# A change to a kernel

A Trainium2 kernel in raw Bass. Each change is traced through the code before it is run; then its result is given, and at the end why.

## The inputs

From the reference program:

~~~python
kernel_name = 'mk_early_fusion_d1_tok_img256_08f12c'
~~~

The reference program's inputs, by name, type and shape:

~~~text
x: float32 [8, 1, 224, 224]
txt: float32 [8, 77, 256]
L0_tok_W: float32 [256, 49]
L0_tok_b: float32 [256]
L0_tok_pos: float32 [1, 1024, 256]
L0_attn_Wq: float32 [256, 256]
L0_attn_bq: float32 [256]
L0_attn_Wk: float32 [256, 256]
L0_attn_bk: float32 [256]
L0_attn_Wv: float32 [256, 256]
L0_attn_bv: float32 [256]
L0_attn_Wo: float32 [256, 256]
L0_attn_bo: float32 [256]
L0_ffn_Wr: float32 [256, 8]
L0_ffn_br: float32 [8]
L0_ffn_W1: float32 [8, 256, 512]
L0_ffn_b1: float32 [8, 512]
L0_ffn_W2: float32 [8, 512, 256]
L0_ffn_b2: float32 [8, 256]
L0_ffn_gamma: float32 [256]
L0_ffn_beta: float32 [256]
~~~

## The kernel

This version passes the check below. Parts that the changes do not touch are left out, as marked.

~~~python
from contextlib import ExitStack
import concourse.bass as bass
from concourse import mybir
F32 = mybir.dt.float32
F32R = mybir.dt.float32r
U32 = mybir.dt.uint32
I32 = mybir.dt.int32
ALU = mybir.AluOpType
ACT = mybir.ActivationFunctionType
AX_X = mybir.AxisListType.X
AX_XY = mybir.AxisListType.XY
P = 128
NB = 8
IMG, PATCH = 224, 7
SIDE = IMG // PATCH
NIMG = SIDE * SIDE
PD = PATCH * PATCH
NTXT = 77
S = NIMG + NTXT
D = 256
DH = D // P
NE, F = 8, 512
FQ = F // P
TOPK = 2
NT = (S + P - 1) // P
TC = 3
NC = NT // TC
CW = TC * P
# ... lines 29 to 32 left out
VW = D + 4
# ... lines 34 to 37 left out
NIT = NIMG // P
NF = TOPK * FQ
NPG = 2 * SIDE // 4
GPI = SIDE // 4
def build(nc, x, txt, Wt, bt, pos, Wq, bq, Wk, bk, Wv, bv, Wo, bo, Wr, br, W1, b1, W2, b2, gamma, beta, out):
    with ExitStack() as ctx:
        def sb(name, shape, dt=F32, into=ctx):
            return into.enter_context(nc.sbuf_tensor(name, shape, dt))
        def sem(name):
            return ctx.enter_context(nc.semaphore(name))
        Z = sb("Z", [P, NB * NT, D])
        ident = sb("ident", [P, P])
        ones = sb("ones", [P, P])
        half_neg = sb("half_neg", [P, TC])
        rstd2 = sb("rstd2", [P, NB * NT])
        nmr2 = sb("nmr2", [P, NB * NT])
        bo_row = sb("bo_row", [P, D])
        acc = sb("acc", [P, NB, D])
        wr_sb = sb("wr_sb", [P, DH, NE])
        br_row = sb("br_row", [NB, NE])
        route_w = sb("route_w", [P, NB * TOPK])
        route_i = sb("route_i", [1, NB * TOPK], I32)
# ... lines 60 to 72 left out
        fold = sb("fold", [P, DH, VW], F32, wl)
        bcol = sb("bcol", [P, 3, DH], F32, wl)
        bbc = sb("bbc", [P, 2, DH, P], F32, wl)
        wt_sb = sb("wt_sb", [P, DH, PD], F32, wl)
        bt_row = sb("bt_row", [P, D], F32, wl)
# ... lines 78 to 91 left out
        v_bias = sb("v_bias", [P, VW], F32, ph)
        g_bias = sb("g_bias", [P, DH], F32, ph)
        posb = sb("posb", [P, NIT, D], F32, ph)
        wtT = sb("wtT", [PD, D], F32, ph)
# ... lines 96 to 107 left out
        smax = sb("smax", [P, TC, 6], F32, ph)
        mask = sb("mask", [P, NB * NT], F32, ph)
        q_zero = sb("q_zero", [P, 2], F32, ph)
# ... lines 111 to 124 stand in the diff
        w1_lo = sb("w1_lo", [P, TOPK, DH, F], F32R, ff)
        w2_hi = sb("w2_hi", [P, TOPK, FQ, D], F32R, ff)
        w2_lo = sb("w2_lo", [P, TOPK, FQ, D], F32R, ff)
        w1_raw = sb("w1_raw", [P, TOPK, DH, F], F32, ff)
        w2_raw = sb("w2_raw", [P, TOPK, FQ, D], F32, ff)
        b2_raw = sb("b2_raw", [P, TOPK, D], F32, ff)
        b1_sb = sb("b1_sb", [P, NB * TOPK * FQ], F32, ff)
        b1_cur = sb("b1_cur", [P, NF], F32, ff)
# ... lines 133 to 139 stand in the diff
        st3 = sb("st3", [P, TC, 6], F32, ff)
        mv3 = sb("mv3", [P, TC, 2], F32, ff)
        ve3 = sb("ve3", [P, TC], F32, ff)
        rs3 = sb("rs3", [P, TC], F32, ff)
        ff.close()
        ps = ctx.enter_context(nc.psum_tensor("ps", [P, 8, 512], F32))
# ... lines 146 to 153 stand in the diff
        ld_ffn = sem("ld_ffn")
        c_ident = sem("c_ident")
        c_zero = sem("c_zero")
# ... lines 157 to 160 left out
        su_bbc = sem("su_bbc")
        su_done = sem("su_done")
# ... lines 163 to 165 left out
        pt_even = sem("pt_even")
        pt_odd = sem("pt_odd")
        pst_ready = sem("pst_ready")
        h_ready = sem("h_ready")
        h_done = sem("h_done")
# ... lines 171 to 178 left out
        xt_lo = sem("xt_lo")
# ... lines 180 to 206 left out
        x2_done = sem("x2_done")
        acc_done = sem("acc_done")
        r_pe = sem("r_pe")
# ... lines 210 to 216 stand in the diff
        w1_hid = sem("w1_hid")
        w1_lod = sem("w1_lod")
        w2_hid = sem("w2_hid")
        w2_lod = sem("w2_lod")
        cur_done = sem("cur_done")
        b2_half = sem("b2_half")
        b2_done = sem("b2_done")
        z_back = sem("z_back")
        kept2 = sem("kept2")
        x2s_ready = sem("x2s_ready")
        zbeta = sem("zbeta")
        x2b_ready = sem("x2b_ready")
        xf_ready = sem("xf_ready")
        xf_hid = sem("xf_hid")
        xf_lod = sem("xf_lod")
# ... lines 232 to 235 left out
        y_ready = sem("y_ready")
        y_done = sem("y_done")
        st3_done = sem("st3_done")
        mv3_done = sem("mv3_done")
        ve3_done = sem("ve3_done")
        rs3_done = sem("rs3_done")
        nrm_done = sem("nrm_done")
        gam_done = sem("gam_done")
        out_ready = sem("out_ready")
        stored = [sem(f"stored{j}") for j in range(TC)]
        XB, Y0 = 4, 5
# ... lines 247 to 252 left out
        def width(c):
            return LASTW if c == NC - 1 else CW
        def nrows(c, j):
            return LASTR if c == NC - 1 and j == TC - 1 else P
        def nxt(b, c):
            return (b + 1, 0) if c == NC - 1 else (b, c + 1)
        def wait_apart(eng, counter, value):
            eng.wait_ge(counter, value)
            eng.sem_inc(waits_apart, 1)
        def z_at(t, r):
            return Z[0:r, bass.ds(t, 1), :].rearrange("p o d -> p (o d)")
        def v_at(V, b, t, r):
            return V[0:r, bass.ds((b % 2) * NT + t, 1), :].rearrange("p o d -> p (o d)")
        def patches(b, lo=0, n=NIMG):
            first = b * NT + NIT // 2
            return Z[0:PD, bass.ds(first, NIT // 2), :].rearrange("p t d -> p (t d)")[:, lo:lo + n]
# ... lines 269 to 275 left out
        def patch_views(g):
            src = ps[0:PD, g % 4, :].rearrange("p (j b i) -> p b i j", j=4, b=NB // 2)
            b0 = (g // GPI) * 4
            return [(patches(b0 + b).rearrange("p (i j) -> p i j", j=SIDE)[:, :, (g % GPI) * 4:(g % GPI) * 4 + 4],
                     src[:, b]) for b in range(4)]
        waits_apart = sem("waits_apart")
        block = ctx.enter_context(nc.Block())
        @block.sync
# ... lines 284 to 290 stand in the diff
            with nc.allow_non_contiguous_dma("three bias vectors laid on partitions, once"):
                for n, b_dram in enumerate((bq, bk, bv)):
                    sp.dma_start(bcol[:, n, :], b_dram.rearrange("(h p) -> p h", p=P)).then_inc(ld_w, 16)
            sp.dma_start(bt_row[:], bt.partition_broadcast(P)).then_inc(ld_w, 16)
            sp.dma_start(v_bias[:, D:D + 1], bq[0:1].partition_broadcast(P)).then_inc(ld_w, 16)
            sp.dma_start(v_bias[:, D + 1:D + 2], bk[0:1].partition_broadcast(P)).then_inc(ld_w, 16)
            sp.dma_start(posb[:], pos[0].rearrange("(t p) d -> p t d", p=P)).then_inc(ld_w, 16)
            sp.dma_start(Z[0:NTXT, :, :].rearrange("p (b t) d -> p b t d", t=NT)[:, :, NT - 1, :],
                         txt.rearrange("b p d -> p b d")).then_inc(ld_txt, 16)
# ... lines 300 to 327 stand in the diff
                    r = nrows(c, j)
                    sp.wait_ge(out_ready, TC + b * NT + c * TC + j + 1)
                    sp.dma_start(out[bass.ds(b, 1), c * CW + j * P:c * CW + j * P + r, :].rearrange("o p d -> (o p) d"),
                                 ob[0:r, j, :]).then_inc(stored[j], 16)
            batches(sp, store)
            for j in range(TC):
                sp.wait_ge(stored[j], 16 * (1 + NB * NC))
        @block.gpsimd
        def _(pool):
            pool.memset(ones[:], 1.0).then_inc(c_zero, 1)
# ... lines 338 to 341 left out
            pool.memset(acc[:], 0.0).then_inc(c_zero, 1)
            for X in (xT_hi, xT_lo):
                for par in range(2):
                    pool.memset(X[:, par, :, S:SE].bitcast(F32), 0.0).then_inc(c_zero, 1)
# ... lines 346 to 351 stand in the diff
                pool.tensor_scalar(ve1[:], mv1[:, :, 1], EPS, None, ALU.add).then_inc(ve1_done, 1)
                pool.wait_ge(ve1_done, b * NC + c + 1)
                pool.tensor_tensor(rs1[:], ve1[:], half_neg[:], ALU.pow).then_inc(rs1_done, 1)
                for j in range(TC):
                    r = nrows(c, j)
                    wait_apart(pool, xn_ready, t + j + 1)
                    pool.tensor_tensor(z_at(t + j, r), z_at(t + j, r), bo_row[0:r, :], ALU.add).then_inc(zb_ready, 1)
            def ln2_sum(b, c, j):
# ... lines 360 to 363 left out
                pool.tensor_scalar(ve2[0:r, j:j + 1], mv2[0:r, j, 1:2], EPS, None, ALU.add).then_inc(ve2_done, 1)
# ... lines 365 to 368 left out
                pool.tensor_scalar(nm2[0:r, j:j + 1], mv2[0:r, j, 0:1], rs2[0:r, j:j + 1], -1.0,
                                   ALU.mult, ALU.mult).then_inc(nmr2_done, 1)
                pool.tensor_copy(rstd2[0:r, bass.ds(t, 1)], rs2[0:r, j:j + 1]).then_inc(kept2, 1)
                wait_apart(pool, nmr2_done, t + 1)
                pool.tensor_copy(nmr2[0:r, bass.ds(t, 1)], nm2[0:r, j:j + 1]).then_inc(kept2, 1)
# ... lines 374 to 404 left out
            pool.memset(rs3[:], 0.0).then_inc(out_ready, TC)
            add_beta(0, 0)
            make_x2b(0, 0)
            def ffn(b, c, has_next):
# ... lines 409 to 412 left out
                for j in range(TC):
                    r = nrows(c, j)
                    wait_apart(pool, mv3_done, t + j + 1)
                    pool.tensor_scalar(ve3[0:r, j:j + 1], mv3[0:r, j, 1:2], EPS, None, ALU.add).then_inc(ve3_done, 1)
                    pool.wait_ge(ve3_done, t + j + 1)
                    pool.tensor_tensor(rs3[0:r, j:j + 1], ve3[0:r, j:j + 1], half_neg[0:r, 0:1], ALU.pow
                                       ).then_inc(rs3_done, 1)
                    if more:
                        make_x2b(*nxt(b, c), [j])
                for j in range(TC):
                    r = nrows(c, j)
                    pool.wait_ge(gam_done, t + j + 1)
                    wait_apart(pool, stored[j], 16 * (b * NC + c + 1))
                    pool.tensor_tensor(ob[0:r, j, :], yb[0:r, j, :], z_at(t + j, r), ALU.add).then_inc(out_ready, 1)
# ... lines 427 to 433 stand in the diff
                for dst, src in patch_views(g):
                    ins = act.activation(dst, src, ACT.Copy)
                ins.then_inc(pt_odd, 1)
            def stage_patches(b, c):
                n = width(c) - NTXT if c == NC - 1 else CW
                act.activation(pst[:, 0:n], patches(b, c * CW, n), ACT.Copy).then_inc(pst_ready, 1)
            def split_xt(b, c, j, bank):
                r = nrows(c, j)
                act.wait_ge(xt_ready, b * NT + c * TC + j + 1)
                act.activation(xs_hi[:, :, j * P:j * P + r], xt_psum(bank, r), ACT.Copy).then_inc(xt_hi, 1)
            def split_v(b, c, j):
                r = nrows(c, j)
                wait_apart(act, v_f, b * NT + c * TC + j + 1)
                act.activation(v_at(V_hi, b, c * TC + j, r), vf[0:r, j % 2, 0:D], ACT.Copy).then_inc(v_hi, 1)
            def split_g(b, c):
                w = width(c)
                for h, bank in ((0, T2), (1, AUX)):
                    act.wait_ge(g_ready, DH * (b * NC + c) + h + 1)
                    act.activation(G_hi[:, h, 0:w], ps[:, bank, 0:w], ACT.Identity, bias=g_bias[:, h:h + 1]
                                   ).then_inc(g_hi, 1)
            def exp_tile(b, c, j):
                r = nrows(c, j)
                act.wait_ge(shift_done, b * NT + c * TC + j + 1)
# ... lines 457 to 476 stand in the diff
                more = has_next or c < NC - 1
                if has_next:
                    wait_apart(act, h_ready, (b + 1) * NIT + c * TC)
                    stage_patches(b + 1, c)
                for j in range(TC):
                    for u in range(NC):
                        act.wait_ge(t_ready, NC * (t + j) + u + 1)
                        act.activation(PT_hi[:, TC * u:TC * (u + 1), :].rearrange("p a b -> p (a b)"),
                                       ps[:, TB[u], 0:CW], ACT.Copy).then_inc(t_hi, 1)
# ... lines 486 to 499 left out
                            split_v(b + 1, c, 0)
                    if j == 2 and has_next:
# ... lines 502 to 515 stand in the diff
                    act.activation(w2_hi[:, k].rearrange("p a b -> p (a b)"), w2_raw[:, k].rearrange("p a b -> p (a b)"),
                                   ACT.Copy, scale=w_cur[:, k:k + 1]).then_inc(w2_hid, 1)
            def split_xf(b, c, h):
# ... lines 519 to 528 stand in the diff
                if c == 0:
                    act.wait_ge(cur_done, 2 * (b + 1))
                for f in range(NF):
                    act.wait_ge(f_ready, n + f + 1)
                    act.wait_ge(h_lod, n + f + 1)
                    act.activation(gel[:, f % 4, 0:w], ps[:, f % 4, 0:w], ACT.Gelu,
                                   bias=b1_cur[:, f:f + 1]).then_inc(gelu_done, 1)
# ... lines 536 to 541 left out
                if has_next or c < NC - 1:
                    split_xf(*nxt(b, c), 1)
# ... lines 544 to 550 stand in the diff
                for dst, src in patch_views(g):
                    ins = dve.tensor_copy(dst, src)
                ins.then_inc(pt_even, 1)
            step = [0]
            def link(ins):
                step[0] += 1
                ins.then_inc(su_v, 1)
# ... lines 558 to 568 stand in the diff
            dve.tensor_copy(wtT[:], ps[0:PD, 5, 0:D]).then_inc(su_wtt, 1)
            dve.wait_ge(su_pe, 3)
            a2 = "p h d -> p (h d)"
# ... lines 572 to 577 stand in the diff
            link(dve.tensor_copy(g_bias[:], ps[:, 5, 16:16 + DH]))
            link(dve.tensor_copy(WV_hi[:], fold[:]))
            link(dve.tensor_tensor(WV_lo[:], fold[:], WV_hi[:].bitcast(F32), ALU.subtract))
# ... lines 581 to 598 stand in the diff
                    if T < NIT:
                        wait_apart(dve, h_done, b * NIT + T + 1)
                    dve.bn_stats(st1[0:r, j, :], z_at(t + j, r)).then_inc(st1_done, 1)
                for j in range(TC):
                    r = nrows(c, j)
                    wait_apart(dve, st1_done, t + j + 1)
                    dve.bn_aggr(mv1[0:r, j, :], st1[0:r, j, :]).then_inc(mv1_done, 1)
            def normal1(b, c):
                t = b * NT + c * TC
                dve.wait_ge(rs1_done, b * NC + c + 1)
                for j in range(TC):
                    r = nrows(c, j)
                    dve.tensor_scalar(xn[0:r, j, :], z_at(t + j, r), mv1[0:r, j, 0:1], rs1[0:r, j:j + 1],
                                      ALU.subtract, ALU.mult).then_inc(xn_ready, 1)
            def low_xt(b, c, j, bank):
# ... lines 614 to 616 left out
                dve.tensor_tensor(xs_lo[:, :, s], xt_psum(bank, r), xs_hi[:, :, s].bitcast(F32), ALU.subtract
                                  ).then_inc(xt_lo, 1)
            def copy_xT(b, c):
                n = width(c)
                dve.wait_ge(xt_lo, b * NT + c * TC + TC)
# ... lines 622 to 624 left out
            def value_sum(b, c, j, bank):
                r = nrows(c, j)
                t = b * NT + c * TC + j
                used = 3 * (t if j == 0 else t - 1)
                if type(used) is not int or used > 0:
                    dve.wait_ge(v_info, used)
                dve.wait_ge(v_ready, t + 1)
                dve.tensor_tensor(vf[0:r, j % 2, :], ps[0:r, bank, 0:VW], v_bias[0:r, :], ALU.add).then_inc(v_f, 1)
# ... lines 633 to 674 left out
            def finish(b, c, j):
# ... lines 676 to 679 left out
                T = c * TC + j
                dve.wait_ge(x2_done, 2 + t - (T > 0))
                dve.wait_ge(o_ready, t + 1)
                dve.scalar_tensor_tensor(out=zs[0:r, T % 2, :], in0=ps[0:r, OB, 0:D], scalar=smax[0:r, j, 5:6],
                                         in1=z_at(t, r), op0=ALU.mult, op1=ALU.add).then_inc(o_done, 1)
                dve.wait_ge(o_done, t + 1)
                dve.bn_stats(st2[0:r, j, :], zs[0:r, T % 2, :]).then_inc(st2_done, 1)
                dve.tensor_copy(z_at(t, r), zs[0:r, T % 2, :]).then_inc(z_back, 1)
# ... lines 688 to 702 stand in the diff
            shift(0, 0, 0)
            def body(b, c, has_next):
                t = b * NT + c * TC
                more = has_next or c < NC - 1
                for j in range(TC):
                    invert_sum(b, c, j)
                    for u in range(NC):
                        dve.wait_ge(t_hi, NC * (t + j) + u + 1)
                        s = slice(TC * u, TC * (u + 1))
                        dve.tensor_tensor(PT_lo[:, s, :].rearrange("p a b -> p (a b)"), ps[:, TB[u], 0:CW],
                                          PT_hi[:, s, :].rearrange("p a b -> p (a b)").bitcast(F32), ALU.subtract
                                          ).then_inc(t_lo, 1)
                    mask_sum(b, c, j)
# ... lines 716 to 722 stand in the diff
                        finish(b, c, 0)
                        if has_next:
                            low_xt(b + 1, c, 0, AUX)
# ... lines 726 to 736 left out
                    if j == 2:
                        if more:
                            shift(*nxt(b, c), 0)
                        if has_next:
                            value_sum(b + 1, c, 1, T0)
                            value_sum(b + 1, c, 2, T1)
                            low_v(b + 1, c, 1)
# ... lines 744 to 749 stand in the diff
                ins.then_inc(r_v, 1)
                dve.wait_ge(r_v, rstep[0])
            sm = lambda i: small[:, i, :]
            dve.wait_ge(r_pe, 1)
            rlink(dve.tensor_scalar(meanT[:], ps[:, 0, 0:DH * NB].rearrange("p (h b) -> p h b", h=DH), 1.0 / S, None,
                                    ALU.mult))
            dve.wait_ge(r_pe, 2)
# ... lines 757 to 759 left out
            dve.wait_ge(r_a, 1)
            rlink(dve.reciprocal(small[:, 9, 3:4], small[:, 9, 1:2]))
            rlink(dve.tensor_scalar(sm(2), sm(1), small[:, 9, 3:4], None, ALU.mult))
            dve.wait_ge(r_pe, 3)
# ... lines 764 to 769 left out
            dve.wait_ge(r_a, 2)
# ... lines 771 to 775 left out
            dve.wait_ge(r_a, 3)
            rlink(dve.reciprocal(small[:, 11, 3:4], small[:, 11, 1:2]))
            rlink(dve.tensor_scalar(small[:, 14, 0:TOPK], small[:, 7, 0:TOPK], small[:, 11, 3:4], None, ALU.mult))
            for k in range(TOPK):
# ... lines 780 to 850 stand in the diff
                n = NF * (b * NC + c)
                w = width(c)
                more = has_next or c < NC - 1
                for f in range(NF + 1):
# ... lines 855 to 857 left out
                    if f:
                        g = f - 1
# ... lines 860 to 867 stand in the diff
                    low_xf(*nxt(b, c), 0)
                if c == NC - 1 and has_next:
                    take_cur(b + 1)
                    low_w1(b + 1)
                    dve.wait_ge(x2b_ready, NT * (b + 1))
# ... lines 873 to 883 left out
        def _(pe):
            pe.wait_ge(c_ident, 1)
            for g in range(NPG):
                if g % GPI == 0:
                    pe.wait_ge(im_act if g else im_dve, 1)
                if g >= 4:
                    pe.wait_ge(pt_odd if g % 2 else pt_even, (g - 4) // 2 + 1)
# ... lines 891 to 915 left out
            for hd in range(DH):
# ... lines 917 to 919 left out
                for he in range(DH):
                    pe.matmul(ps[:, 5, hd * 4 + 2:hd * 4 + 3], wq_sb[:, he, d], bcol[:, 1, he:he + 1],
                              start=(he == 0), stop=(he == DH - 1))
                for he in range(DH):
# ... lines 924 to 930 stand in the diff
                m = pe.matmul(ps[:, 4, D:D + 1], bbc[:, 0, he, :], bcol[:, 1, he:he + 1],
                              start=(he == 0), stop=(he == DH - 1))
            m.then_inc(su_pe, 1)
            pe.wait_ge(su_done, 1)
# ... lines 935 to 941 left out
            def embed(c, j, bank):
                m = pe.matmul(ps[:, bank, 0:D], pst[:, j * P:(j + 1) * P], wtT[:], start=True, stop=True)
                m.then_inc(h_ready, 1)
            def turn_xn(b, c, j, bank):
                r = nrows(c, j)
                pe.wait_ge(xn_ready, b * NT + c * TC + j + 1)
                for h in range(DH):
                    m = pe.transpose(ps[:, bank, h * P:h * P + r], xn[0:r, j, h * P:(h + 1) * P], ident[0:r, 0:r])
                m.then_inc(xt_ready, 1)
# ... lines 951 to 986 left out
            def attend(b, c, j):
# ... lines 988 to 994 left out
                for u in range(NC):
                    pe.wait_ge(t_lo, NC * t + u + 1)
                    for kt in range(u * TC, (u + 1) * TC):
                        kr = LASTR if kt == NT - 1 else P
                        for PT, V in ((PT_hi, V_hi), (PT_hi, V_lo), (PT_lo, V_hi)):
                            m = pe.matmul(ps[0:r, OB, 0:D], PT[0:kr, kt, 0:r], v_at(V, b, kt, kr),
# ... lines 1001 to 1018 stand in the diff
            scores_of(0, 0, 0)
            def body(b, c, has_next):
                t = b * NT + c * TC
                more = has_next or c < NC - 1
                pn = (b + 1) * NT + c * TC if has_next else NB * NT
                hn = (b + 1) * NIT + c * TC
                m = b * NC + c
                bn, cn = nxt(b, c)
# ... lines 1027 to 1033 stand in the diff
                    if c < NC - 1:
                        pe.wait_ge(t_lo, NC * t + 2)
                        embed(c, 2, T1)
# ... lines 1037 to 1040 left out
                if has_next:
                    pe.wait_ge(h_done, hn + 1)
# ... lines 1043 to 1057 left out
                    scores_of(bn, cn, 0)
                if has_next:
                    pe.wait_ge(t_lo, NC * (t + 2) + 1)
# ... lines 1061 to 1074 stand in the diff
            m.then_inc(r_pe, 1)
            pe.wait_ge(r_v, 6)
            pe.matmul(ps[0:NB, 2, 0:NE], ones[0:NB, 0:NB], small[:, 2, :], start=True, stop=True).then_inc(r_pe, 1)
# ... lines 1078 to 1093 stand in the diff
                t = b * NT + c * TC
# ... lines 1095 to 1104 stand in the diff
                          [[W[:, k, h, q * P:(q + 1) * P] for h in range(DH)] for W in (w1_hi, w1_lo)],
# ... lines 1106 to 1113 stand in the diff
                    i = 0
# ... lines 1115 to 1120 stand in the diff
                                            start=(i == 0), stop=(i == 3 * NF - 1))
                            i += 1
                    ins.then_inc(y_ready, 1)
                    if j == 0 and more:
                        pe.wait_ge(xf_lod, DH * (m + 1) + 1)
# ... lines 1126 to 1144 left out
~~~

## The check

Each version is built for the chip and then run in the instruction-level simulator with its race detector on. The run must end, and the outputs must be finite and agree with the reference within bounds. A version can fail by a data race, a semaphore race, a deadlock, NaN or inf, wrong values, a read of memory that it has not written, or a refusal by the build. The simulator fills memory that was never written with NaN and refuses most reads of bytes that still belong to an earlier tile.

## Change 1, to the kernel above

~~~diff
--- before.py
+++ after.py
@@ -111,14 +111,15 @@
         c_row = sb("c_row", [P, NB * NT], F32, ph)
         ph.close()
         ff = ExitStack()
+        x2s = sb("x2s", [P, TC, D], F32, ff)
+        xf_hi = sb("xf_hi", [P, DH, CW], F32R, ff)
+        xf_lo = sb("xf_lo", [P, DH, CW], F32R, ff)
         small = sb("small", [NB, 16, NE], F32, ff)
         top_i = sb("top_i", [NB, NE], U32, ff)
         diag_w = sb("diag_w", [NB, NB, TOPK], F32, ff)
         meanT = sb("meanT", [P, DH, NB], F32, ff)
         gamma_row = sb("gamma_row", [P, D], F32, ff)
         beta_row = sb("beta_row", [P, D], F32, ff)
-        xf_hi = sb("xf_hi", [P, DH, CW], F32R, ff)
-        xf_lo = sb("xf_lo", [P, DH, CW], F32R, ff)
         h_hi = sb("h_hi", [P, TOPK * FQ, CW], F32R, ff)
         h_lo = sb("h_lo", [P, TOPK * FQ, CW], F32R, ff)
         w1_hi = sb("w1_hi", [P, TOPK, DH, F], F32R, ff)
@@ -133,7 +134,6 @@
         w_cur = sb("w_cur", [P, TOPK], F32, ff)
         b2_sum = sb("b2_sum", [P, D], F32, ff)
         gel = sb("gel", [P, 4, CW], F32, ff)
-        x2s = sb("x2s", [P, TC, D], F32, ff)
         x2b = sb("x2b", [P, TC, D], F32, ff)
         yb = sb("yb", [P, TC, D], F32, ff)
         ob = sb("ob", [P, TC, D], F32, ff)
@@ -146,8 +146,12 @@
         scores = ps[:, 0:3, 0:SW]
         T0, T1, T2, AUX, OB = 3, 4, 5, 6, 7
         TB = (T0, T1, T2)
+        SB = (0, 1, 2)
+        def embed_psum(T):
+            return ps[:, (OB, 0, 1, 2)[T // 2 % 4], T % 2 * D:(T % 2 + 1) * D]
         ld_w = sem("ld_w")
-        ld_img = sem("ld_img")
+        ld_img = [sem(f"ld_img{g}") for g in range(2)]
+        posb_done = sem("posb_done")
         ld_txt = sem("ld_txt")
         ld_pos = sem("ld_pos")
         ld_rows = sem("ld_rows")
@@ -210,7 +214,7 @@
         r_v = sem("r_v")
         r_a = sem("r_a")
         r_idx = sem("r_idx")
-        w1_in = sem("w1_in")
+        w1_in = [sem(f"w1_in{k}") for k in range(TOPK)]
         w2_in = sem("w2_in")
         b1_in = sem("b1_in")
         b2_in = sem("b2_in")
@@ -284,7 +288,7 @@
         def _(sp):
             for g in range(2):
                 sp.dma_start(img[:, g, :], x[4 * g:4 * g + 4, 0].rearrange("b (i r) w -> (b i) (r w)", r=PATCH)
-                             ).then_inc(ld_img, 16)
+                             ).then_inc(ld_img[g], 16)
             for w_dram, w_sb in ((Wq, wq_sb), (Wk, wk_sb), (Wv, wv_sb), (Wo, wo_sb)):
                 sp.dma_start(w_sb[:], w_dram.rearrange("(h p) d -> p h d", p=P)).then_inc(ld_w, 16)
             sp.dma_start(wt_sb[:], Wt.rearrange("(h p) k -> p h k", p=P)).then_inc(ld_w, 16)
@@ -300,28 +304,32 @@
             sp.dma_start(bo_row[:], bo.partition_broadcast(P)).then_inc(ld_rows, 16)
             sp.dma_start(br_row[:], br.partition_broadcast(NB)).then_inc(ld_rows, 16)
             sp.dma_start(wr_sb[:], Wr.rearrange("(h p) e -> p h e", p=P)).then_inc(ld_rows, 16)
+            sp.wait_ge(x2s_ready, TC)
+            sp.dma_start(gamma_row[:], gamma.partition_broadcast(P)).then_inc(ld_ffn, 16)
+            sp.dma_start(beta_row[:], beta.partition_broadcast(P)).then_inc(ld_ffn, 16)
             sp.wait_ge(r_v, 16)
             sp.dma_start(route_i[:], top_i[:, 0:TOPK].bitcast(I32)).then_inc(r_idx, 16)
             sp.wait_ge(r_idx, 16)
             def load_experts(b):
-                for k in range(TOPK):
-                    e = sp.value_load(route_i[0:1, bass.ds(b * TOPK + k, 1)], min_val=0, max_val=NE - 1)
+                experts = [sp.value_load(route_i[0:1, bass.ds(b * TOPK + k, 1)], min_val=0, max_val=NE - 1)
+                           for k in range(TOPK)]
+                for k, e in enumerate(experts):
                     sp.dma_start(w1_raw[:, k], W1[bass.ds(e, 1)].rearrange("o (h p) f -> p (o h) f", p=P)
-                                 ).then_inc(w1_in, 16)
+                                 ).then_inc(w1_in[k], 16)
+                for k, e in enumerate(experts):
                     with nc.allow_non_contiguous_dma("an expert's bias laid on partitions"):
                         sp.dma_start(b1_sb[:, bass.ds((b * TOPK + k) * FQ, FQ)],
                                      b1[bass.ds(e, 1)].rearrange("o (q p) -> p (o q)", p=P)).then_inc(b1_in, 16)
+                    sp.dma_start(b2_raw[:, k], b2[bass.ds(e, 1)].rearrange("o d -> (o d)").partition_broadcast(P)
+                                 ).then_inc(b2_in, 16)
+                for k, e in enumerate(experts):
                     sp.dma_start(w2_raw[:, k], W2[bass.ds(e, 1)].rearrange("o (q p) d -> p (o q) d", p=P)
                                  ).then_inc(w2_in, 16)
-                    sp.dma_start(b2_raw[:, k], b2[bass.ds(e, 1)].rearrange("o d -> (o d)").partition_broadcast(P)
-                                 ).then_inc(b2_in, 16)
-            sp.dma_start(gamma_row[:], gamma.partition_broadcast(P)).then_inc(ld_ffn, 16)
-            sp.dma_start(beta_row[:], beta.partition_broadcast(P)).then_inc(ld_ffn, 16)
             load_experts(0)
             def store(b, c, has_next):
                 if c == 0 and has_next:
-                    sp.wait_ge(w1_lod, b + 1)
-                    sp.wait_ge(w2_lod, b + 1)
+                    sp.wait_ge(w1_lod, TOPK * (b + 1))
+                    sp.wait_ge(w2_lod, TOPK * (b + 1))
                     sp.wait_ge(b2_done, b + 1)
                     load_experts(b + 1)
                 for j in range(TC):
@@ -346,6 +354,14 @@
             pool.wait_ge(c_zero, 1)
             pool.affine_select(out=ident[:], in_=ones[:], compare_op=ALU.is_equal, fill=0.0, base=0,
                                pattern=[[-1, P]], channel_multiplier=1).then_inc(c_ident, 1)
+            pool.wait_ge(ld_w, 16 * 12)
+            for n, which in enumerate((0, 2)):
+                for h in range(DH):
+                    pool.tensor_scalar(bbc[:, n, h, :], ones[:], bcol[:, which, h:h + 1], None, ALU.mult
+                                       ).then_inc(su_bbc, 1)
+            pool.memset(fold[:], 0.0).then_inc(su_bbc, 1)
+            pool.tensor_tensor(posb[:], posb[:], bt_row[:].unsqueeze(1).to_broadcast([P, NIT, D]), ALU.add
+                               ).then_inc(posb_done, 1)
             def ln1_and_bo(b, c):
                 t = b * NT + c * TC
                 wait_apart(pool, mv1_done, t + TC)
@@ -427,7 +443,7 @@
             batches(pool, ffn)
         @block.scalar
         def _(act):
-            act.wait_ge(ld_img, 32)
+            act.wait_ge(ld_img[1], 16)
             act.activation(*image_views(1), ACT.Copy).then_inc(im_act, 1)
             for g in range(1, NPG, 2):
                 act.wait_ge(pt_ready, g + 1)
@@ -457,20 +473,17 @@
                 act.activation(probs[0:r, 0:S].rearrange("p (a b) -> p a b", b=SW), scores[0:r], ACT.Exp, bias=smax[0:r, j, 2:3], scale=SCALE,
                                accum_out=smax[0:r, j, 3:4]).then_inc(exp_done, 1)
             act.wait_ge(su_done, 1)
-            act.wait_ge(pt_even, NPG // 2)
-            act.wait_ge(pt_odd, NPG // 2)
             for c in range(NC):
                 if c:
-                    act.wait_ge(h_ready, c * TC)
-                stage_patches(0, c)
-                if c:
                     act.wait_ge(xt_copied, 2 * c)
-                for j, bank in ((0, AUX), (1, T0), (2, T1)):
+                for j, bank in enumerate(TB):
                     split_xt(0, c, j, bank)
                 for j in range(TC):
                     split_v(0, c, j)
             split_g(0, 0)
             act.wait_ge(c_zero, 9)
+            act.wait_ge(pt_even, NPG // 2)
+            act.wait_ge(pt_odd, NPG // 2)
             exp_tile(0, 0, 0)
             def body(b, c, has_next):
                 t = b * NT + c * TC
@@ -502,14 +515,11 @@
                         split_v(b + 1, c, 1)
                         split_v(b + 1, c, 2)
             batches(act, body)
-            for n, (need, dst, src, w) in enumerate(((4, 1, 0, NE), (12, 4, 3, NE), (17, 7, 6, TOPK))):
-                act.wait_ge(r_v, need)
-                act.activation(small[:, dst, 0:w], small[:, src, 0:w], ACT.Exp, bias=small[:, 9 + n, 0:1],
-                               accum_out=small[:, 9 + n, 1:2]).then_inc(r_a, 1)
             def split_w1(b):
-                act.wait_ge(w1_in, 16 * TOPK * (b + 1))
-                act.activation(w1_hi[:].rearrange("p a b c -> p (a b c)"), w1_raw[:].rearrange("p a b c -> p (a b c)"),
-                               ACT.Copy).then_inc(w1_hid, 1)
+                for k in range(TOPK):
+                    act.wait_ge(w1_in[k], 16 * (b + 1))
+                    act.activation(w1_hi[:, k].rearrange("p a b -> p (a b)"), w1_raw[:, k].rearrange("p a b -> p (a b)"),
+                                   ACT.Copy).then_inc(w1_hid, 1)
             def split_w2(b):
                 act.wait_ge(w2_in, 16 * TOPK * (b + 1))
                 for k in range(TOPK):
@@ -519,10 +529,14 @@
                 w = width(c)
                 act.wait_ge(xf_ready, DH * (b * NC + c) + h + 1)
                 act.activation(xf_hi[:, h, 0:w], ps[:, XB, 0:w], ACT.Copy).then_inc(xf_hid, 1)
-            act.wait_ge(r_v, 22)
             split_xf(0, 0, 0)
             split_xf(0, 0, 1)
+            for n, (need, dst, src, w) in enumerate(((4, 1, 0, NE), (12, 4, 3, NE), (17, 7, 6, TOPK))):
+                act.wait_ge(r_v, need)
+                act.activation(small[:, dst, 0:w], small[:, src, 0:w], ACT.Exp, bias=small[:, 9 + n, 0:1],
+                               accum_out=small[:, 9 + n, 1:2]).then_inc(r_a, 1)
             split_w1(0)
+            act.wait_ge(r_v, 22)
             def ffn(b, c, has_next):
                 n = NF * (b * NC + c)
                 w = width(c)
@@ -544,7 +558,7 @@
             batches(act, ffn)
         @block.vector
         def _(dve):
-            dve.wait_ge(ld_img, 32)
+            dve.wait_ge(ld_img[0], 16)
             dve.tensor_copy(*image_views(0)).then_inc(im_dve, 1)
             for g in range(0, NPG, 2):
                 dve.wait_ge(pt_ready, g + 1)
@@ -558,11 +572,6 @@
                 dve.wait_ge(su_v, step[0])
             dve.wait_ge(ld_w, 16 * 12)
             dve.wait_ge(c_zero, 9)
-            for n, which in enumerate((0, 2)):
-                for h in range(DH):
-                    ins = dve.tensor_scalar(bbc[:, n, h, :], ones[:], bcol[:, which, h:h + 1], None, ALU.mult)
-                    link(ins)
-            dve.memset(fold[:], 0.0).then_inc(su_bbc, 1)
             dve.wait_ge(su_pe, 1)
             dve.tensor_copy(woT[:].rearrange("p h d -> p (h d)"), ps[:, 4, :]).then_inc(su_wot, 1)
             dve.wait_ge(su_pe, 2)
@@ -572,6 +581,7 @@
             link(dve.tensor_copy(A_hi[:].rearrange(a2), ps[:, 6, :]))
             link(dve.tensor_tensor(A_lo[:].rearrange(a2), ps[:, 6, :], A_hi[:].rearrange(a2).bitcast(F32), ALU.subtract))
             dve.wait_ge(su_pe, 4)
+            dve.wait_ge(su_bbc, 5)
             link(dve.tensor_copy(fold[:, :, 0:D], ps[:, 7, :].rearrange("p (h d) -> p h d", h=DH)))
             dve.wait_ge(su_pe, 5)
             link(dve.tensor_copy(fold[:, :, D:D + 3], ps[:, 5, 0:8].rearrange("p (h d) -> p h d", h=DH)[:, :, 0:3]))
@@ -581,18 +591,19 @@
             dve.wait_ge(su_pe, 6)
             link(dve.tensor_copy(v_bias[:, 0:D], ps[:, 4, 0:D]))
             link(dve.tensor_copy(v_bias[:, D + 2:D + 3], ps[:, 4, D:D + 1]))
-            link(dve.memset(v_bias[:, D + 3:VW], 0.0))
-            dve.tensor_tensor(posb[:], posb[:], bt_row[:].unsqueeze(1).to_broadcast([P, NIT, D]), ALU.add
-                              ).then_inc(su_done, 1)
+            dve.memset(v_bias[:, D + 3:VW], 0.0).then_inc(su_done, 1)
             dve.wait_ge(su_done, 1)
+            dve.wait_ge(posb_done, 1)
             dve.wait_ge(ld_txt, 16)
-            def tokens(b, c):
+            def add_tokens(b, c, at):
                 t = b * NT + c * TC
-                for j, bank in ((0, AUX), (1, T0), (2, T1)):
+                for j in range(TC):
                     T = c * TC + j
                     if T < NIT:
                         dve.wait_ge(h_ready, b * NIT + T + 1)
-                        dve.tensor_tensor(z_at(t + j, P), ps[:, bank, 0:D], posb[:, T, :], ALU.add).then_inc(h_done, 1)
+                        dve.tensor_tensor(z_at(t + j, P), at[j], posb[:, T, :], ALU.add).then_inc(h_done, 1)
+            def moments(b, c):
+                t = b * NT + c * TC
                 for j in range(TC):
                     T = c * TC + j
                     r = nrows(c, j)
@@ -688,15 +699,25 @@
                 wait_apart(dve, st2_done, t + 1)
                 dve.bn_aggr(mv2[0:r, j, :], st2[0:r, j, :]).then_inc(mv2_done, 1)
             for c in range(NC):
-                tokens(0, c)
-                normal1(0, c)
-                for j, bank in ((0, AUX), (1, T0), (2, T1)):
+                if c == 1:
+                    dve.wait_ge(h_ready, NIT)
+                add_tokens(0, c, [embed_psum(c * TC + j) for j in range(TC)])
+                if c == 0:
+                    moments(0, 0)
+            normal1(0, 0)
+            moments(0, 1)
+            for c in range(NC):
+                for j, bank in enumerate(TB):
                     low_xt(0, c, j, bank)
                 copy_xT(0, c)
-                value_sum(0, c, 0, T2)
-                value_sum(0, c, 1, AUX)
+                if c < NC - 1:
+                    normal1(0, c + 1)
+                if c == 0:
+                    moments(0, 2)
+                value_sum(0, c, 0, SB[0])
+                value_sum(0, c, 1, SB[1])
                 low_v(0, c, 0)
-                value_sum(0, c, 2, T0)
+                value_sum(0, c, 2, SB[2])
                 low_v(0, c, 1)
                 low_v(0, c, 2)
             low_g(0, 0)
@@ -716,7 +737,8 @@
                     if j == 0:
                         shift(b, c, 1)
                         if has_next:
-                            tokens(b + 1, c)
+                            add_tokens(b + 1, c, [ps[:, bank, 0:D] for bank in (AUX, T0, T1)])
+                            moments(b + 1, c)
                     if j == 1:
                         if has_next:
                             normal1(b + 1, c)
@@ -744,6 +766,66 @@
                             low_v(b + 1, c, 2)
                         finish(b, c, 2)
             batches(dve, body)
+            def low_w1(b):
+                v = "p a b -> p (a b)"
+                for k in range(TOPK):
+                    dve.wait_ge(w1_hid, TOPK * b + k + 1)
+                    dve.tensor_tensor(w1_lo[:, k].rearrange(v), w1_raw[:, k].rearrange(v),
+                                      w1_hi[:, k].rearrange(v).bitcast(F32), ALU.subtract).then_inc(w1_lod, 1)
+            def take_cur(b):
+                dve.wait_ge(b1_in, 16 * TOPK * (b + 1))
+                dve.tensor_copy(b1_cur[:], b1_sb[:, bass.ds(b * NF, NF)]).then_inc(cur_done, 1)
+                dve.tensor_copy(w_cur[:], route_w[:, bass.ds(b * TOPK, TOPK)]).then_inc(cur_done, 1)
+            def low_w2(b, k):
+                dve.wait_ge(w2_hid, TOPK * b + k + 1)
+                v = "p a b -> p (a b)"
+                dve.scalar_tensor_tensor(out=w2_lo[:, k].rearrange(v), in0=w2_raw[:, k].rearrange(v),
+                                         scalar=route_w[:, bass.ds(b * TOPK + k, 1)],
+                                         in1=w2_hi[:, k].rearrange(v).bitcast(F32),
+                                         op0=ALU.mult, op1=ALU.subtract).then_inc(w2_lod, 1)
+            def sum_b2(b):
+                dve.wait_ge(b2_in, 16 * TOPK * (b + 1))
+                dve.tensor_scalar(b2_sum[:], b2_raw[:, 0, :], route_w[:, bass.ds(b * TOPK, 1)], None, ALU.mult
+                                  ).then_inc(b2_half, 1)
+                dve.wait_ge(b2_half, b + 1)
+                dve.scalar_tensor_tensor(out=b2_sum[:], in0=b2_raw[:, 1, :], scalar=route_w[:, bass.ds(b * TOPK + 1, 1)],
+                                         in1=b2_sum[:], op0=ALU.mult, op1=ALU.add).then_inc(b2_done, 1)
+            def low_xf(b, c, h):
+                w = width(c)
+                dve.wait_ge(xf_hid, DH * (b * NC + c) + h + 1)
+                dve.tensor_tensor(xf_lo[:, h, 0:w], ps[:, XB, 0:w], xf_hi[:, h, 0:w].bitcast(F32), ALU.subtract
+                                  ).then_inc(xf_lod, 1)
+            def ln3(b, c, j):
+                t = b * NT + c * TC + j
+                r = nrows(c, j)
+                dve.wait_ge(x2b_ready, t + 1)
+                dve.wait_ge(out_ready, t + 1)
+                dve.wait_ge(y_ready, t + 1)
+                dve.tensor_tensor(yb[0:r, j, :], ps[0:r, Y0 + j, 0:D], x2b[0:r, j, :], ALU.add).then_inc(y_done, 1)
+                dve.wait_ge(y_done, TC + t + 1)
+                dve.bn_stats(st3[0:r, j, :], yb[0:r, j, :]).then_inc(st3_done, 1)
+                wait_apart(dve, st3_done, t + 1)
+                dve.bn_aggr(mv3[0:r, j, :], st3[0:r, j, :]).then_inc(mv3_done, 1)
+            def norm3(b, c, j):
+                t = b * NT + c * TC + j
+                r = nrows(c, j)
+                dve.wait_ge(rs3_done, t + 1)
+                dve.tensor_scalar(yb[0:r, j, :], yb[0:r, j, :], mv3[0:r, j, 0:1], rs3[0:r, j:j + 1],
+                                  ALU.subtract, ALU.mult).then_inc(nrm_done, 1)
+                dve.wait_ge(nrm_done, t + 1)
+                dve.tensor_tensor(yb[0:r, j, :], yb[0:r, j, :], gamma_row[0:r, :], ALU.mult).then_inc(gam_done, 1)
+            def make_x2s(b, c, j):
+                t = b * NT + c * TC + j
+                r = nrows(c, j)
+                dve.wait_ge(x2b_ready, b * NT + (c - 1) * TC + j + 1)
+                dve.tensor_scalar(x2s[0:r, j, :], z_at(t, r), rstd2[0:r, bass.ds(t, 1)], nmr2[0:r, bass.ds(t, 1)],
+                                  ALU.mult, ALU.add).then_inc(x2s_ready, 1)
+            dve.wait_ge(kept2, 2 * TC)
+            for j in range(TC):
+                dve.tensor_scalar(x2s[:, j, :], z_at(j, P), rstd2[:, j:j + 1], nmr2[:, j:j + 1], ALU.mult, ALU.add
+                                  ).then_inc(x2s_ready, 1)
+            low_xf(0, 0, 0)
+            low_xf(0, 0, 1)
             rstep = [0]
             def rlink(ins):
                 rstep[0] += 1
@@ -780,71 +862,10 @@
                 rlink(dve.tensor_scalar(diag_w[:, :, k], ident[0:NB, 0:NB], small[:, 14, k:k + 1], None, ALU.mult))
             dve.wait_ge(r_pe, 4)
             rlink(dve.tensor_copy(route_w[:], ps[:, 3, 0:NB * TOPK]))
-            def low_w1(b):
-                dve.wait_ge(w1_hid, b + 1)
-                v = "p a b c -> p (a b c)"
-                dve.tensor_tensor(w1_lo[:].rearrange(v), w1_raw[:].rearrange(v), w1_hi[:].rearrange(v).bitcast(F32),
-                                  ALU.subtract).then_inc(w1_lod, 1)
-            def take_cur(b):
-                dve.wait_ge(b1_in, 16 * TOPK * (b + 1))
-                dve.tensor_copy(b1_cur[:], b1_sb[:, bass.ds(b * NF, NF)]).then_inc(cur_done, 1)
-                dve.tensor_copy(w_cur[:], route_w[:, bass.ds(b * TOPK, TOPK)]).then_inc(cur_done, 1)
-            def low_w2(b):
-                for k in range(TOPK):
-                    dve.wait_ge(w2_hid, TOPK * b + k + 1)
-                    v = "p a b -> p (a b)"
-                    ins = dve.scalar_tensor_tensor(
-                        out=w2_lo[:, k].rearrange(v), in0=w2_raw[:, k].rearrange(v),
-                        scalar=route_w[:, bass.ds(b * TOPK + k, 1)], in1=w2_hi[:, k].rearrange(v).bitcast(F32),
-                        op0=ALU.mult, op1=ALU.subtract)
-                ins.then_inc(w2_lod, 1)
-            def sum_b2(b):
-                dve.wait_ge(b2_in, 16 * TOPK * (b + 1))
-                dve.tensor_scalar(b2_sum[:], b2_raw[:, 0, :], route_w[:, bass.ds(b * TOPK, 1)], None, ALU.mult
-                                  ).then_inc(b2_half, 1)
-                dve.wait_ge(b2_half, b + 1)
-                dve.scalar_tensor_tensor(out=b2_sum[:], in0=b2_raw[:, 1, :], scalar=route_w[:, bass.ds(b * TOPK + 1, 1)],
-                                         in1=b2_sum[:], op0=ALU.mult, op1=ALU.add).then_inc(b2_done, 1)
-            def low_xf(b, c, h):
-                w = width(c)
-                dve.wait_ge(xf_hid, DH * (b * NC + c) + h + 1)
-                dve.tensor_tensor(xf_lo[:, h, 0:w], ps[:, XB, 0:w], xf_hi[:, h, 0:w].bitcast(F32), ALU.subtract
-                                  ).then_inc(xf_lod, 1)
-            def ln3(b, c, j):
-                t = b * NT + c * TC + j
-                r = nrows(c, j)
-                dve.wait_ge(x2b_ready, t + 1)
-                dve.wait_ge(out_ready, t + 1)
-                dve.wait_ge(y_ready, t + 1)
-                dve.tensor_tensor(yb[0:r, j, :], ps[0:r, Y0 + j, 0:D], x2b[0:r, j, :], ALU.add).then_inc(y_done, 1)
-                dve.wait_ge(y_done, TC + t + 1)
-                dve.bn_stats(st3[0:r, j, :], yb[0:r, j, :]).then_inc(st3_done, 1)
-                wait_apart(dve, st3_done, t + 1)
-                dve.bn_aggr(mv3[0:r, j, :], st3[0:r, j, :]).then_inc(mv3_done, 1)
-            def norm3(b, c, j):
-                t = b * NT + c * TC + j
-                r = nrows(c, j)
-                dve.wait_ge(rs3_done, t + 1)
-                dve.tensor_scalar(yb[0:r, j, :], yb[0:r, j, :], mv3[0:r, j, 0:1], rs3[0:r, j:j + 1],
-                                  ALU.subtract, ALU.mult).then_inc(nrm_done, 1)
-                dve.wait_ge(nrm_done, t + 1)
-                dve.tensor_tensor(yb[0:r, j, :], yb[0:r, j, :], gamma_row[0:r, :], ALU.mult).then_inc(gam_done, 1)
-            def make_x2s(b, c, j):
-                t = b * NT + c * TC + j
-                r = nrows(c, j)
-                dve.wait_ge(x2b_ready, b * NT + (c - 1) * TC + j + 1)
-                dve.tensor_scalar(x2s[0:r, j, :], z_at(t, r), rstd2[0:r, bass.ds(t, 1)], nmr2[0:r, bass.ds(t, 1)],
-                                  ALU.mult, ALU.add).then_inc(x2s_ready, 1)
-            dve.wait_ge(kept2, 2 * NB * NT)
-            for j in range(TC):
-                dve.tensor_scalar(x2s[:, j, :], z_at(j, P), rstd2[:, j:j + 1], nmr2[:, j:j + 1], ALU.mult, ALU.add
-                                  ).then_inc(x2s_ready, 1)
-            dve.wait_ge(ld_ffn, 32)
-            sum_b2(0)
-            low_xf(0, 0, 0)
-            low_xf(0, 0, 1)
             take_cur(0)
             low_w1(0)
+            sum_b2(0)
+            dve.wait_ge(ld_ffn, 32)
             dve.memset(st3[:, 0, :], 0.0).then_inc(h_lod, 4)
             dve.memset(st3[:, 1, :], 0.0).then_inc(y_done, TC)
             def ffn(b, c, has_next):
@@ -860,8 +881,8 @@
                         dve.wait_ge(h_hid, n + g + 1)
                         dve.tensor_tensor(h_lo[:, g, 0:w], gel[:, g % 4, 0:w], h_hi[:, g, 0:w].bitcast(F32),
                                           ALU.subtract).then_inc(h_lod, 1)
-                    if c == 0 and f == 2:
-                        low_w2(b)
+                    if c == 0 and f in (4, 6):
+                        low_w2(b, (f - 4) // 2)
                     if more and 1 <= f < 1 + TC:
                         make_x2s(*nxt(b, c), f - 1)
                 if more:
@@ -924,7 +945,7 @@
                     m = pe.matmul(ps[:, 5, 16 + hd:17 + hd], wk_sb[:, he, d], bcol[:, 0, he:he + 1],
                                   start=(he == 0), stop=(he == DH - 1))
             m.then_inc(su_pe, 1)
-            pe.wait_ge(su_bbc, 1)
+            pe.wait_ge(su_bbc, 4)
             for he in range(DH):
                 pe.matmul(ps[:, 4, 0:D], bbc[:, 1, he, :], woT[:, he, :], start=(he == 0), stop=(he == DH - 1))
             for he in range(DH):
@@ -1001,18 +1022,30 @@
                                           start=(n == 0), stop=(n == 3 * NT - 1))
                             n += 1
                 m.then_inc(o_ready, 1)
+            def turn_x2(b, c, h):
+                m = b * NC + c
+                pe.wait_ge(x2s_ready, TC * (m + 1))
+                for j in range(TC):
+                    r = nrows(c, j)
+                    i = pe.transpose(ps[:, XB, j * P:j * P + r], x2s[0:r, j, h * P:(h + 1) * P], ident[0:r, 0:r])
+                i.then_inc(xf_ready, 1)
+            def sum_tokens(b):
+                for h in range(DH):
+                    m = pe.matmul(ps[:, 0, h * NB + b:h * NB + b + 1], acc[:, b, h * P:(h + 1) * P], ones[:, 0:1],
+                                  start=True, stop=True)
+                return m
+            pe.wait_ge(pt_even, GPI // 2)
+            pe.wait_ge(pt_odd, GPI // 2)
+            for T in range(NIT):
+                pe.matmul(embed_psum(T), patches(0, T * P, P), wtT[:], start=True, stop=True).then_inc(h_ready, 1)
             for c in range(NC):
-                pe.wait_ge(pst_ready, c + 1)
-                if c:
+                for j, bank in enumerate(TB):
+                    turn_xn(0, c, j, bank)
+                if c == 0:
+                    pe.wait_ge(h_done, NIT)
+                else:
                     pe.wait_ge(v_f, c * TC)
-                for j, bank in ((0, AUX), (1, T0), (2, T1)):
-                    if c * TC + j < NIT:
-                        embed(c, j, bank)
-                for j, bank in ((0, AUX), (1, T0), (2, T1)):
-                    turn_xn(0, c, j, bank)
-                for j, bank in ((0, T2), (1, AUX), (2, T0)):
-                    if j:
-                        pe.wait_ge(xt_lo, c * TC + j)
+                for j, bank in enumerate(SB):
                     values(0, c, j, bank)
             pe.wait_ge(v_f, NT)
             queries(0, 0)
@@ -1027,7 +1060,7 @@
                 turn_probs(b, c, 0, [[(v_f, pn - 1)], [(v_f, pn)], []])
                 scores_of(b, c, 1)
                 if has_next:
-                    pe.wait_ge(pst_ready, (b + 1) * NC + c + 1)
+                    pe.wait_ge(pst_ready, b * NC + c + 1)
                     embed(c, 0, AUX)
                     pe.wait_ge(t_lo, NC * t + 1)
                     embed(c, 1, T0)
@@ -1061,14 +1094,17 @@
                     values(b + 1, c, 1, T0)
                     pe.wait_ge(t_lo, NC * (t + 2) + 2)
                     values(b + 1, c, 2, T1)
+                elif c == NC - 1:
+                    pe.wait_ge(acc_done, (NB - 1) * NT)
+                    for e in range(NB - 1):
+                        sum_tokens(e)
                 attend(b, c, 2)
             batches(pe, body)
+            turn_x2(0, 0, 0)
+            pe.wait_ge(xf_lod, 1)
+            turn_x2(0, 0, 1)
             pe.wait_ge(acc_done, NB * NT)
-            for h in range(DH):
-                for b in range(NB):
-                    m = pe.matmul(ps[:, 0, h * NB + b:h * NB + b + 1], acc[:, b, h * P:(h + 1) * P], ones[:, 0:1],
-                                  start=True, stop=True)
-            m.then_inc(r_pe, 1)
+            sum_tokens(NB - 1).then_inc(r_pe, 1)
             pe.wait_ge(r_v, 1)
             for h in range(DH):
                 m = pe.matmul(ps[0:NB, 1, 0:NE], meanT[:, h, :], wr_sb[:, h, :], start=(h == 0), stop=(h == DH - 1))
@@ -1078,16 +1114,6 @@
             pe.wait_ge(r_v, 21)
             pe.matmul(ps[:, 3, 0:NB * TOPK], ones[0:NB, :], diag_w[:].rearrange("p b k -> p (b k)"),
                       start=True, stop=True).then_inc(r_pe, 1)
-            def turn_x2(b, c, h):
-                m = b * NC + c
-                pe.wait_ge(x2s_ready, TC * (m + 1))
-                for j in range(TC):
-                    r = nrows(c, j)
-                    i = pe.transpose(ps[:, XB, j * P:j * P + r], x2s[0:r, j, h * P:(h + 1) * P], ident[0:r, 0:r])
-                i.then_inc(xf_ready, 1)
-            turn_x2(0, 0, 0)
-            pe.wait_ge(xf_lod, 1)
-            turn_x2(0, 0, 1)
             def ffn(b, c, has_next):
                 m = b * NC + c
                 n = NF * m
@@ -1095,10 +1121,10 @@
                 w = width(c) + width(c) % 2
                 more = has_next or c < NC - 1
                 pe.wait_ge(xf_lod, DH * (m + 1))
-                if c == 0:
-                    pe.wait_ge(w1_lod, b + 1)
                 for f in range(NF):
                     k, q = f // FQ, f % FQ
+                    if c == 0 and q == 0:
+                        pe.wait_ge(w1_lod, TOPK * b + k + 1)
                     if f >= 4:
                         pe.wait_ge(gelu_done, n + f - 3)
                     three(ps[:, f % 4, 0:w],
@@ -1106,8 +1132,6 @@
                           [[X[:, h, 0:w] for h in range(DH)] for X in (xf_hi, xf_lo)]).then_inc(f_ready, 1)
                 if more:
                     turn_x2(*nxt(b, c), 0)
-                if c == 0:
-                    pe.wait_ge(w2_lod, b + 1)
                 for j in range(TC):
                     r = nrows(c, j)
                     pe.wait_ge(y_done, t + j + 1)
@@ -1115,6 +1139,8 @@
                     for f in range(NF):
                         if j == 0:
                             pe.wait_ge(h_lod, 4 + n + f + 1)
+                            if c == 0 and f % FQ == 0:
+                                pe.wait_ge(w2_lod, TOPK * b + f // FQ + 1)
                         k, q = f // FQ, f % FQ
                         for H, W in ((h_hi, w2_hi), (h_hi, w2_lo), (h_lo, w2_hi)):
                             ins = pe.matmul(ps[0:r, Y0 + j, 0:D], H[:, f, j * P:j * P + r], W[:, k, q, :],
~~~

### Trace

1. Hunks in order.
 - Allocation: `x2s`, `xf_hi`, `xf_lo` move to the front of `ff` (3072 bytes each per partition).
 - Names: `SB`, `embed_psum`, `ld_img` and `w1_in` as lists, `posb_done`.
 - sync: one semaphore per image half; gamma/beta loads wait on `x2s_ready`; expert loads are regrouped; `w1_lod`/`w2_lod` counts scale by TOPK.
 - gpsimd: takes over the `bbc` products, the `fold` memset and the `posb` add.
 - scalar: waits only on `ld_img[1]`; staging of image 0 is removed; the `pt_even`/`pt_odd` waits move down to before `exp_tile(0, 0, 0)`; `split_w1` goes per expert; the routing exps follow `split_xf`.
 - vector: setup shrinks; `tokens` splits into `add_tokens` and `moments`; the prologue is reordered; the FFN helpers move up; `kept2` wait becomes `2 * TC`.
 - tensor: `su_bbc` 4; image 0 is embedded straight from `patches` into banks 7, 0, 1, 2; prologue banks become 3-5 and 0-2; `sum_tokens`, `turn_x2` and the w1/w2 waits move.

2. Image halves. DVE copies `image_views(0)` after `ld_img[0]` 16, ACT copies view 1 after `ld_img[1]` 16. Each DMA has its own semaphore, so 16 means landed. PE waits `im_act if g else im_dve`. Closed.

3. Pool setup. `bbc` gives four increments and `fold` a fifth. PE waits `su_bbc` 4 before reading `bbc`; DVE waits 5 before copying into `fold`. Inputs: `ld_w` 16*12 covers `bcol`, `bt_row` and `posb`; `ones` was written by Pool, which waits `c_zero` 1. All operands are SBUF, legal for GpSimd. DVE waits `posb_done` 1 before `add_tokens`. Closed.

4. Embedding image 0: data. PE reads `patches(0, T * P, P)`, Z tiles 4 to 7, rows 0:49. Groups 0 to 7 carry images 0 to 3, four even and four odd. PE waits `pt_even` 4 and `pt_odd` 4, so all of image 0's patches are written. The overwrite of tiles 4 to 7 comes from `add_tokens(0, 1, ...)`, T = 3..5, behind `dve.wait_ge(h_ready, NIT)`. For c = 0 the tiles are 0 to 2, outside the patches. `wtT` precedes `su_done` on DVE. The data side holds.

5. Embedding image 0: banks. `(OB, 0, 1, 2)[T // 2 % 4]` gives T 0,1 bank 7; T 2,3 bank 0; T 4,5 bank 1; T 6,7 bank 2. Who last read those banks? `patch_views(g)` reads `ps[0:PD, g % 4, :]`, g from 0 to 15. DVE takes even g (banks 0 and 2), ACT takes odd g (banks 1 and 3).
 - Banks 0 and 2: DVE finishes g = 12 and 14 before its setup, and PE waits `su_done` 1. Ordered.
 - Bank 7: DVE reads it into `fold` before `su_done`. Ordered.
 - Bank 1: last reader is ACT at g = 13, the seventh odd group, so completion means `pt_odd` 7. In the PE group loop the wait is `(g - 4) // 2 + 1`: g = 5 gives 1, g = 13 gives 5, g = 15 gives 6. Six covers odd groups 1, 3, 5, 7, 9, 11. The new wait is `pt_odd` 4, weaker still.

6. Could another chain carry ACT's g = 13 to PE? `su_done` comes from DVE. DVE up to that point waits on `ld_img[0]`, `pt_ready` (PE), `ld_w`, `c_zero`, `su_pe` (PE), `su_bbc` (Pool) and its own `su_v`. Pool's setup waits `ld_w` and `c_zero`. None is signalled by ACT after g = 11. On the ACT side, g = 13 needs only `pt_ready` 14, then reads at its own pace. Formerly ACT waited `pt_odd` NPG // 2 before `stage_patches(0, c)`, and PE waited `pst_ready`; that chain was the order, and both ends left the prologue. PE lines 891 to 915 and 935 to 941 are left out; the printed weight work around them uses banks 4 to 7, so nothing printed there needs `pt_odd`.
 Thus the matmul for T = 4, `ps[:, 1, 0:256]`, and ACT's copy out of `ps[0:49, 1, :]` for g = 13 touch the same bank and partitions with no order. The Trainium skill's PSUM page says that a TensorE write and a ScalarE read of one bank and quadrant must be guarded by a semaphore, since the hardware does not arbitrate.

7. A second place of the same kind: bank 3. `turn_xn(0, 0, 0, 3)` writes it after `xn_ready` 1. That comes from DVE `normal1` behind Pool's `rs1_done` and DVE's moments. No ACT signal again, while ACT's g = 15 read of bank 3 needs `pt_odd` 8. The loop's wait at g = 15 covers only six. Unordered too, though met later than bank 1.

8. ACT order in the prologue. `split_xt(0, c, j, bank)` waits `xt_ready`; DVE `low_xt` follows; `values` write `SB` banks 0 to 2 after `h_done` 8 at c = 0 and `v_f` c*TC afterwards. `turn_xn` at c = 1 reuses banks 3 to 5 after `xn_ready`, whose `normal1(0, 1)` DVE issues behind `copy_xT(0, 0)`, which waits `xt_lo` 3. No cycle: `moments(0, 1)` needs `h_done` 6, DVE's own.

9. Steady staging. `stage_patches(1, 0)` waits `h_ready` 8, met by the prologue; PE waits `pst_ready` b*NC + c + 1 = 1. At b = 0, c = 1 these are 11 and 2, after three more embeds. At b = 6, c = 2: 62 and 21. Counts agree.

10. FFN counts. `w1_lod` is two per batch: at b = 0, q = 0 PE waits 1 then 2; SP waits TOPK*(b + 1) before reloading. `w2_lod` comes at f = 4 and 6, within `range(NF + 1)`; PE waits 1 and 2. `split_w1` uses a per-k `w1_in[k]` 16*(b + 1). Consistent.

11. Early tail. `turn_x2(0, 0, 0)` writes bank 4 after `x2s_ready` 3, which DVE gives after `finish`, itself behind `o_ready`. `sum_tokens(e)` uses bank 0 columns under the last `attend`, after `acc_done` 63. Whether `x2s`, `xf_hi`, `xf_lo` and `gamma_row` land on `ph` bytes that Pool's last `ln2_sum` still uses rests on left-out allocations and lines 374 to 404; with `kept2` now 6 this cannot be settled here.

12. Weighing. The sums, counts and new operands hold. The unordered pair of step 6 sits early in the program and is independent of data; it may be far apart in time, since DVE's setup is long, but a detector that asks for ordering sees none. The forecast is a data race on PSUM bank 1 between the embed matmuls T = 4, 5 and ACT's patch copy g = 13, with bank 3 next. A hidden wait in the left-out PE lines is the main way it could still pass.

Verdict before the run: it fails with a data race (chance of passing: 27 in 100).

### Result

The version failed with a data race.

~~~text
PsumBankConflict: PSUM bank conflict (core 0): PE WRITE(ps) and the earlier Activation READ(ps) both use PSUM bank 1, partitions 0-31, and nothing orders them: the earlier instruction is Activation instruction #29 and engine PE is only synchronized with Activation instructions through #25.
Prior Instruction I-1307 : ACT Activation out=[dt.float32@Z_set+17172:[[18432, 49], [32, 32], [1, 4]]] in=[dt.float32@ps_set+608:[[4096, 49], [1, 32], [128, 4]], 0, 1, 0] func=ActivationFunctionType.Copy  update:S[pt_odd]++1
Current Instruction I-4611 :  PE Matmult out=[dt.float32@ps_set+512:[[4096, 128], [1, 256]]] in=[dt.float32@wtT_set:[[256, 49], [1, 256]], dt.float32@Z_set+1536:[[18432, 49], [1, 128]]] start_tensor_calc=True stop_tensor_calc=True tile_size=(64, 128) tile_position=(0, 0)  update:S[h_ready]++1
~~~

## Trying a fix

Step 6 found this fault. The write is T = 4: `ps_set+512` is bank 1 and `Z_set+1536` is tile 4 plus 512. Activation #29 is the last copy of g = 13, #25 that of g = 11, hence `pt_odd` 6. PE must wait `pt_odd` 8, which also covers step 7. Likewise, T = 0 and 1 share bank 7: DVE needs `h_ready` 4 before reading.

~~~diff
--- before.py
+++ after.py
@@ -700,6 +700,5 @@
                 dve.bn_aggr(mv2[0:r, j, :], st2[0:r, j, :]).then_inc(mv2_done, 1)
             for c in range(NC):
-                if c == 1:
-                    dve.wait_ge(h_ready, NIT)
+                dve.wait_ge(h_ready, NIT if c else 4)
                 add_tokens(0, c, [embed_psum(c * TC + j) for j in range(TC)])
                 if c == 0:
@@ -1036,5 +1035,5 @@
                 return m
             pe.wait_ge(pt_even, GPI // 2)
-            pe.wait_ge(pt_odd, GPI // 2)
+            pe.wait_ge(pt_odd, NPG // 2)
             for T in range(NIT):
                 pe.matmul(embed_psum(T), patches(0, T * P, P), wtT[:], start=True, stop=True).then_inc(h_ready, 1)
~~~

Count 8 is reached once ACT has finished g = 15, so banks 1 and 3 are free before any embed. Count 4 closes banks 7 and 0 before `add_tokens(0, 0, ...)` reads them, while T = 4 to 7 write banks 1 and 2. Neither wait makes a cycle: ACT needs only `pt_ready`, and the embeds need nothing further from DVE. The main risk is a later fault that this one hid, chiefly the early `x2s` writes over left-out `ph` tensors. Chance of passing: 66 in 100.

The patched version passed the check.

The run confirms that the patched version passes the check; it was not run on a chip. The patch cures the fault. Count 7 just before T = 4 would do for bank 1 and count 8 before `turn_xn` for bank 3, so the wait gives up some overlap of T = 0 to 3 with ACT's last groups. DVE's T = 0 now also waits for T = 3, though for bank 7 alone `h_ready` 2 would do: count 4 is what T = 2 needs, since it shares bank 0 with T = 3. The `h_ready` hunk was not tested alone, so it is not proven.

## Why change 1 failed

The rule that decides the case is the bank rule, found in the message and in the Trainium skill's PSUM page: a TensorE write and a ScalarE read of one bank and quadrant need a semaphore between them, and a collision raises an error and gives wrong data. Before the change, ACT's wait before `stage_patches(0, c)` and PE's on `pst_ready` protected these lines. A chip is exposed if the two overlap; whether the long setup keeps them apart was not run.

The trace in hindsight. The forecast was right; steps 5 and 6 decided it and hold. One detail of step 4 is off: `add_tokens(0, 1, ...)` overwrites tiles 3 to 5, and tiles 6 and 7 are overwritten by `add_tokens(0, 2, ...)`; both stand behind the same `h_ready` wait, so its conclusion holds. The result settles the doubt about left-out PE lines: none gave the order past #25. Step 7's bank 3 pair, not reported by a run, is closed in the patched version by the `pt_odd` 8 wait. The trace missed another likely fault, also not reported by a run: packing two tiles per bank lets DVE read T = 0 in bank 7 after `h_ready` 1 while PE writes T = 1 there, and likewise T = 2 and 3 in bank 0. The patched version's `h_ready` 4 orders both pairs. Step 11 left the aliasing open; the first run stopped too early to reach it, and the patched version passed with that layout unchanged.

To carry over. When a staging step that carried a semaphore chain is removed, recount which earlier PSUM readers the remaining waits cover, bank by bank. When two results are packed in one bank, check the reader of the first against the write of the second.
